# A change to a kernel

A Trainium2 kernel in raw Bass. Each change is traced through the code before it is run; then its result is given, and at the end why.

## The inputs

From the reference program:

~~~python
kernel_name = 'mk_prb_d1_jaxref_r8_0ba156'
~~~

The reference program's inputs, by name, type and shape:

~~~text
L0_attn_X: float32 [2, 1024, 256]
L0_attn_W_in: float32 [256, 768]
L0_attn_b_in: float32 [768]
L0_attn_W_out: float32 [256, 256]
L0_attn_b_out: float32 [256]
L0_attn_gamma: float32 [256]
L0_attn_beta: float32 [256]
L0_ffn_gate_w: float32 [16, 256]
L0_ffn_w_gate: float32 [16, 256, 176]
L0_ffn_w_up: float32 [16, 256, 176]
L0_ffn_w_down: float32 [16, 176, 256]
L0_ffn_sw_gate: float32 [256, 352]
L0_ffn_sw_up: float32 [256, 352]
L0_ffn_sw_down: float32 [352, 256]
~~~

## The kernel

This version passes the check below. Parts that the changes do not touch are left out, as marked.

~~~python
from contextlib import ExitStack
import concourse.bass as bass
from concourse import mybir
P = 128
TOKENS, D, BATCH = 2048, 256, 2
TILES = TOKENS // P
G = 4
GROUPS = TILES // G
TILES_B = TILES // BATCH
DC = D // P
ROT = D // 2
HALF = ROT // 2
E, TOP, CAP = 16, 4, 128
# ... lines 14 to 19 stand in the diff
IS = 352
SC = [P, P, IS - 2 * P]
ROW = D + E
SLOT_A, SLOT_B = 8, 16
# ... lines 24 to 27 left out
RANK_OFF = 64 - 15 / 32
# ... lines 29 to 36 stand in the diff
        ("D", 3, 0), ("D", 3, 1))
KEYS = ((), (0,), (1, 2), (3, 4), (5,), (6,), (7,), (8, 9), (10, 11), (12,), (13,), (14,), (15,), (), (), ())
SUMS = {9: 0, 14: 1}
M_BANK = ((5, 5), (4, 0))
# ... lines 41 to 51 left out
AX = mybir.AxisListType
C_ID = 0
# ... lines 54 to 59 left out
C_ALL = C_SPARE + 1
# ... lines 61 to 63 left out
H_IB = H_EXP + E
# ... lines 65 to 71 stand in the diff
            return ctx.enter_context(nc.sbuf_tensor(name, shape, dt))
        def sem(name):
            return ctx.enter_context(nc.semaphore(name))
        def sems(name, n):
            return [sem(f"{name}{i}") for i in range(n)]
        rows = nc.dram_tensor("rows", (TOKENS + CAP, ROW), F32, kind="Internal").ap()
        ysum = nc.dram_tensor("ysum", (TOKENS + CAP, D), F32, kind="Internal").ap()
        cst, hst = sb("cst", [P, C_ALL]), sb("hst", [P, H_ALL], F16)
        ident = cst[:, C_ID:C_ID + P]
# ... lines 81 to 98 stand in the diff
        k_all = yin = x_all
        xn_all = sb("xn_all", [P, TILES, XW])
# ... lines 101 to 108 left out
        zero = acc[:, :, :].rearrange("p b n -> p (b n)")[:, 0:ROW]
        cs, acol = sb("cs", [P, BATCH, 4]), sb("acol", [P, BATCH, DC])
        mx, left = sb("mx", [P, TILES, TOP + 8]), sb("left", [P, TILES, E])
        mask16 = sb("mask16", [P, TILES, E], F16)
        ex, em, wd = sb("ex", [P, TILES, E]), sb("em", [P, 3 * G, E]), sb("wd", [P, TILES, E])
        zsum, esum, einv = sb("zsum", [P, TILES]), sb("esum", [P, TILES]), sb("einv", [P, TILES])
# ... lines 115 to 117 left out
        one_junk = sb("one_junk", [P, 1])
        slot_e, idx = sb("slot_e", [P, E]), sb("idx", [P, E], I32)
        xg, eo = sb("xg", [P, G, ROW]), sb("eo", [P, G, D])
# ... lines 121 to 127 stand in the diff
        hot = home_b[:, :].bitcast(F16).rearrange("p (k n) -> p k n", k=2)
        n_a, n_b = G * SLOT_A * E, G * SLOT_B * E
        oa = hot[:, :, 0:n_a].rearrange("p k (t n) -> p k t n", t=G)
# ... lines 131 to 142 stand in the diff
            return ap.bitcast(F32)
# ... lines 144 to 158 stand in the diff
            sem(n) for n in ("mx_done", "left_done", "mask_done", "exs_done", "exp_done"))
        rank_done, ra_done, rb_done, hot_done, oat_done, oat_pool, table_done = (
            sem(n) for n in ("rank_done", "ra_done", "rb_done", "hot_done", "oat_done", "oat_pool", "table_done"))
        wd_chain, wd_done, tb_chain, spread_done, slot_done, idx_done = (
            sem(n) for n in ("wd_chain", "wd_done", "tb_chain", "spread_done", "slot_done", "idx_done"))
        xt_e, xgt_done, gu_done, silu_done, mid_done, d_done, eo_done, scat_done = (
            sem(n) for n in ("xt_e", "xgt_done", "gu_done", "silu_done", "mid_done", "d_done", "eo_done", "scat_done"))
        sh_done, sg_done, sm_done, hi_m, lo_m, dn_done, kept = (
            sem(n) for n in ("sh_done", "sg_done", "sm_done", "hi_m", "lo_m", "dn_done", "kept"))
        vsq_done, ksq_done, wp_done, w_done, prod_done, tab_done, acc_done = (
            sem(n) for n in ("vsq_done", "ksq_done", "wp_done", "w_done", "prod_done", "tab_done", "acc_done"))
        red_done, cs_done, comb_done, acol_done, aw_done, m_done, m_hi, m_lo = (
# ... lines 171 to 177 left out
        rows_v = rows.rearrange("(t p) d -> p t d", p=P)
        ysum_v = ysum.rearrange("(t p) d -> p t d", p=P)
        w_v = w_in.rearrange("(c p) n -> p c n", p=P)
# ... lines 181 to 184 left out
        def los_of(t):
            return t + 1 if t < 2 else 2 + t // 2
# ... lines 187 to 192 left out
        def _(sp):
# ... lines 194 to 201 left out
            def load_expert(e):
                j = e % G
                sp.dma_start(wgu[:, j, :, :], w_gu[e, :, :].rearrange("(c p) n -> p c n", p=P)).then_inc(ew_in[j], 16)
                sp.dma_start(wdn[:, j, 0, :], w_dn[e, 0:P, :]).then_inc(ew_in[j], 16)
                sp.dma_start(wdn[0:I2, j, 1, :], w_dn[e, P:I, :]).then_inc(ew_in[j], 16)
# ... lines 207 to 245 stand in the diff
                load_expert(e)
            sp.wait_ge(acc_done, TILES)
            sp.wait_ge(scat_done, 16 * E)
            for g in (2, 3, 0, 1):
                sp.dma_start(yin[:, g * G:(g + 1) * G, :], ysum_v[:, g * G:(g + 1) * G, :]).then_inc(y_in[g], 16)
            for t in range(0, 2 * G, 2):
                sp.wait_ge(ot_dve, min(t + 2, 5))
                if t >= G:
                    sp.wait_ge(ot_pool, (9, 11)[t // 2 - 2])
                sp.dma_start(out_v[:, t:t + 2, :], sh[:, t:t + 2, :]).then_inc(out_sent[t // 2], 16)
            for sent in out_sent:
# ... lines 257 to 262 stand in the diff
            pool.memset(minus_row[:, :], 0.0).then_inc(ones_set, 1)
            pool.memset(one_row[:, :], 1.0).then_inc(ones_set, 1)
            pool.memset(one_col[:, :], 1.0).then_inc(ones_set, 1)
            pool.memset(mx[:, :, 0:TOP], NO_LOGIT).then_inc(ones_set, 1)
            pool.memset(expo[:, :, 0], 0.5).then_inc(ones_set, 1)
# ... lines 268 to 273 stand in the diff
                pool.wait_ge(rr_done, k + 1)
                nc.gpsimd.tensor_tensor(vv[:, a:b], mv[:, a:b, 1], rr[:, a:b], ALU.mult).then_inc(v2_pool, 1)
                nc.gpsimd.tensor_scalar(nm[:, a:b], mv[:, a:b, 0], -1.0, 0.0, ALU.mult, ALU.add).then_inc(v2_pool, 1)
# ... lines 277 to 297 left out
            def tokens_half(g):
                pool.wait_ge(hot_done, 2 * g + 1)
                pool.wait_ge(table_done, g - 1)
# ... lines 301 to 310 stand in the diff
                pool.wait_ge(wq_done, 2)
                pool.wait_ge(bqc_done, 1)
                nc.gpsimd.tensor_copy(wqt[:, :, 0], bqc[:, :]).then_inc(wq_done, 1)
# ... lines 314 to 324 left out
            def weights(k):
                a, b = G * k, G * k + G
                pool.wait_ge(vsq_done, b)
                pool.wait_ge(ksq_done, b)
                nc.gpsimd.tensor_tensor(wprod[:, a:b], nrm[:, a:b, 0], nrm[:, a:b, 1], ALU.mult).then_inc(wp_done, 1)
                pool.wait_ge(wp_done, k + 1)
# ... lines 331 to 342 stand in the diff
                if e + 3 < E:
# ... lines 344 to 349 stand in the diff
                nc.gpsimd.tensor_tensor(sh[:, t, :], sh[:, t, :], yin[:, t, :], ALU.add).then_inc(ot_pool, 1)
# ... lines 351 to 358 left out
                add_y(t)
# ... lines 360 to 366 stand in the diff
            nc.scalar.activation(one_junk[:, :], one_col[:, :], ACT.Exp).then_inc(table_set, 1)
            def weights_hi(k, cs_, n, after):
                act.wait_ge(wf_done, after)
# ... lines 370 to 380 left out
            def keep_keys(i):
                act.wait_ge(k_done, i + 1)
                nc.scalar.activation(k_all[:, i, :], bank[4 + i % 2][:, 0:D], ACT.Copy).then_inc(k_kept, 1)
# ... lines 384 to 393 left out
            def square(t, keys):
                if t >= 2:
                    act.wait_ge(ksq_done if keys else vsq_done, t - 1)
                if keys:
# ... lines 398 to 403 stand in the diff
            hi_one(1)
            for t in range(TILES):
# ... lines 406 to 415 left out
                for i in KEY_STEPS[t] if t != 2 else ():
# ... lines 417 to 436 stand in the diff
                g, c = q // 3, q % 3
                n, k = SC[c], q % 2
                if q >= 2:
                    act.wait_ge(sm_done, q - 1)
                act.wait_ge(sh_done, q + 1)
                nc.scalar.activation(sg[0:n, k, :], bank[pair][0:n, :], ACT.Silu).then_inc(sg_done, 1)
# ... lines 443 to 454 left out
            def silu(e):
# ... lines 456 to 459 left out
                nc.scalar.activation(sil[:, k, 0, :], bank[k][:, 0:P], ACT.Silu).then_inc(silu_done, 1)
                nc.scalar.activation(sil[0:I2, k, 1, :], bank[k][0:I2, 2 * P:3 * P], ACT.Silu).then_inc(silu_done, 1)
            def weigh(e):
                j = e % G
                if e >= G:
                    act.wait_ge(scat_done, 16 * (e - G + 1))
                act.wait_ge(d_done, e + 1)
                nc.scalar.activation(eo[:, j, :], bank[5][:, 0:D], ACT.Copy, scale=xg[:, j, D + e:D + e + 1]).then_inc(eo_done, 1)
            def scaled_out(b):
                act.wait_ge(acol_done, 2 * b + 2)
                act.wait_ge(mix_in, 32)
                for c in range(DC):
                    nc.scalar.activation(aw[:, b, c, :], wo[:, c, :], ACT.Copy, scale=acol[:, b, c:c + 1]).then_inc(aw_done, 1)
# ... lines 473 to 478 stand in the diff
            shared(0, 0)
# ... lines 480 to 486 left out
            for e in range(E):
                last = FILL[e - 1] if e else ("S", 0, 1)
# ... lines 489 to 515 left out
        def _(dve):
# ... lines 517 to 570 left out
            def one_hots(g):
# ... lines 572 to 583 left out
                nc.vector.tensor_tensor(oa[:, k, :, :].rearrange("p t (a e) -> p t a e", e=E), ra[:, :, :].unsqueeze(2).to_broadcast([P, G, SLOT_A, E]),
                                        iota_a.unsqueeze(1).to_broadcast([P, G, SLOT_A, E]), ALU.is_equal).then_inc(hot_done, 1)
# ... lines 586 to 594 stand in the diff
                dve.wait_ge(wd_chain, 5 * k + 1)
                nc.vector.tensor_reduce(esum[:, a:b], em[:, 0:n, :], axis=AX.X, op=ALU.add).then_inc(wd_chain, 1)
                dve.wait_ge(wd_chain, 5 * k + 3)
                nc.vector.scalar_tensor_tensor(esum[:, a:b], zsum[:, a:b], 1e-20, esum[:, a:b], ALU.mult, ALU.add).then_inc(wd_chain, 1)
                dve.wait_ge(wd_chain, 5 * k + 4)
                nc.vector.reciprocal(einv[:, a:b], esum[:, a:b]).then_inc(wd_chain, 1)
                dve.wait_ge(wd_chain, 5 * k + 5)
                nc.vector.tensor_tensor(wd[:, a:b, :], em[:, 0:n, :], einv[:, a:b].unsqueeze(2).to_broadcast([P, n, E]), ALU.mult).then_inc(wd_done, 1)
            def fold(c, cols, row):
                n = cols.stop - cols.start
# ... lines 605 to 628 stand in the diff
                nc.vector.tensor_tensor(wkvr_s[:, c, 1, 0:VR], wf[:, c, 0:VR], f(wkvr_s[:, c, 0, 0:VR]), ALU.subtract).then_inc(wlo_done, 1)
# ... lines 630 to 638 stand in the diff
                if t % 2 == 0 and t // 2 + 1 < TILES // 2:
                    lo_pair(t // 2 + 1)
                if t == 0:
                    dve.wait_ge(whi_done, 3)
                    nc.vector.tensor_tensor(wkvr_s[:, :, 1, VR:VRK], wf[:, :, VR:VRK], f(wkvr_s[:, :, 0, VR:VRK]), ALU.subtract).then_inc(klo_done, 1)
                if t == 3:
# ... lines 645 to 666 stand in the diff
            dve.wait_ge(tb_chain, 1)
            nc.vector.tensor_reduce(tb[:, :], diag[:, :, :], axis=AX.X, op=ALU.add).then_inc(tb_chain, 1)
            dve.wait_ge(tb_chain, 2)
            nc.vector.tensor_tensor(spread[:, :, :], tb[:, :].unsqueeze(1).to_broadcast([P, SLOT_A, SLOT_B]),
                                    cst[:, C_ASEL:C_ASEL + SLOT_A].unsqueeze(2).to_broadcast([P, SLOT_A, SLOT_B]), ALU.mult).then_inc(spread_done, 1)
            dve.wait_ge(slot_done, 1)
# ... lines 673 to 678 stand in the diff
# ... lines 679 to 685 left out
            def keep(n):
# ... lines 687 to 690 left out
                nc.vector.tensor_tensor(sh[:, pair, :], sh[:, pair, :], bank[unit_bank(n)][:, :].rearrange("p (j n) -> p j n", j=2), ALU.add).then_inc(kept, 1)
            def gated(e):
# ... lines 693 to 698 stand in the diff
# ... lines 699 to 724 left out
            def columns(b):
# ... lines 726 to 734 stand in the diff
            dve.wait_ge(pads_saved, 32)
            dve.wait_ge(zero_set, 2)
# ... lines 737 to 742 stand in the diff
                    columns(SUMS[e - 1])
                if e - 2 in SUMS:
# ... lines 745 to 750 left out
                if q is not None:
# ... lines 752 to 763 stand in the diff
# ... lines 764 to 791 left out
# ... lines 792 to 800 stand in the diff
                for c in range(DC):
                    nc.tensor.matmul(dst, shift[:, c, :], wi[:, c, cols], start=c == 0, stop=False)
# ... lines 803 to 815 stand in the diff
                    if c == 0:
                        pe.wait_ge(pow_done, 2)
                    last = nc.tensor.transpose(bank[t][:, c * P:(c + 1) * P], xn_all[:, t, c * P:(c + 1) * P], ident)
                last.then_inc(t_done, 1)
            def turn_pair(u):
                pe.wait_ge(norm_done, 2 * u)
                pe.wait_ge(lo_done, 1 if u == 1 else u)
                for j in range(2):
                    for c in range(DC):
                        last = nc.tensor.transpose(bank[(u + 1) % 2][:, (j * DC + c) * P:(j * DC + c + 1) * P], xn_all[:, 2 * u + j, c * P:(c + 1) * P], ident)
# ... lines 826 to 836 left out
            def keys(i):
                if i == 0:
                    pe.wait_ge(klo_done, 1)
                if i >= 2:
                    pe.wait_ge(k_kept, i - 1)
                for c in range(DC):
                    last = mm3(bank[4 + i % 2][:, 0:D], xt_all[:, i, 0, c, :], xt_all[:, i, 1, c, :], wkvr_s[:, c, 0, VR:VRK], wkvr_s[:, c, 1, VR:VRK],
                               c == 0, c == DC - 1)
                last.then_inc(k_done, 1)
# ... lines 846 to 860 left out
            def table(g):
                pe.wait_ge(hot_done, 2 * g + 2)
                for j in range(G):
# ... lines 864 to 870 left out
                    last = nc.tensor.matmul(bank[6][:, 0:E * SLOT_B], oat[:, g % 2, j, :], ob[:, g % 2, j, :], start=t == 0, stop=t == TILES - 1)
# ... lines 872 to 874 left out
# ... lines 875 to 880 stand in the diff
# ... lines 881 to 897 left out
            def shared_half(q, pair, k):
                g, c = q // 3, q % 3
                n = SC[c]
                for d in range(DC):
                    xr = xt_all[:, g * G:(g + 1) * G, :, d, :]
                    cols = slice(k * IS + c * P, k * IS + c * P + n)
                    last = mm3(bank[pair + k][0:n, :].rearrange("p (t n) -> p t n", n=P), sw_s[:, d, 0, cols], sw_s[:, d, 1, cols],
                               xr[:, :, 0, :], xr[:, :, 1, :], d == 0, d == DC - 1)
                return last
            def shared(q, pair):
                shared_half(q, pair, 0)
                shared_half(q, pair, 1).then_inc(sh_done, 1)
# ... lines 910 to 930 left out
            def turn_rows(e):
                pe.wait_ge(gath[e % G], 16 * (e // G + 1))
                if e == 0:
                    pe.wait_ge(k_kept, TILES)
                else:
                    pe.wait_ge(xgt_done, e)
                for c in range(DC):
                    last = nc.tensor.transpose(bank[4][:, c * P:(c + 1) * P], xg[:, e % G, c * P:(c + 1) * P], ident)
                last.then_inc(xt_e, 1)
            def gate_up(e):
# ... lines 941 to 945 left out
                for q, (lo_, n) in enumerate(((0, P), (P, P), (2 * P, UP2 + I2))):
                    for c in range(DC):
                        last = nc.tensor.matmul(bank[k][0:n, q * P:(q + 1) * P], wgu[:, j, c, lo_:lo_ + n], xgt[:, k, c, :], start=c == 0, stop=c == DC - 1)
                last.then_inc(gu_done, 1)
            def down(e):
# ... lines 951 to 954 left out
# ... lines 955 to 961 stand in the diff
                for q in range(4):
                    last = nc.tensor.matmul(bank[4][:, q:q + 1], acc[:, b, q * P:(q + 1) * P], one_col[:, :], start=True, stop=True)
# ... lines 964 to 970 left out
            def mixing(b, c):
                pe.wait_ge(aw_done, DC * (b + 1))
                pe.wait_ge(wq_done, 3)
                if b == 0:
# ... lines 975 to 983 stand in the diff
# ... lines 984 to 987 left out
# ... lines 988 to 1010 stand in the diff
# ... lines 1011 to 1053 left out
def kernel(L0_attn_X, L0_attn_W_in, L0_attn_b_in, L0_attn_W_out, L0_attn_b_out, L0_attn_gamma, L0_attn_beta,
# ... lines 1055 to 1058 left out
    order = np.concatenate([np.arange(0, ROT, 2), np.arange(1, ROT, 2), np.arange(ROT, D)])
# ... lines 1060 to 1066 stand in the diff
    sw = np.concatenate([np.asarray(L0_ffn_sw_gate), np.asarray(L0_ffn_sw_up)], axis=1)
    gamma, beta = np.asarray(L0_attn_gamma)[turned], np.asarray(L0_attn_beta)[turned]
# ... lines 1069 to 1072 left out
    trig = np.concatenate([cos, -cos, -sin, -sin], axis=1).astype(np.float32)
    p = np.arange(P)
    same = (p[:, None] % HALF) == (p[None, :] % HALF)
    consts = np.zeros((P, C_ALL), np.float32)
# ... lines 1077 to 1083 left out
    halfs = np.zeros((P, H_ALL), np.float16)
    halfs[:, H_TRI:H_TRI + P] = (p[:, None] < p[None, :]) / 16 - 64 * np.eye(P)
    halfs[:, H_ONE:H_ONE + P] = 1 / 16
    halfs[:, H_EXP:H_EXP + E] = (p[:, None] % E) == np.arange(E)[None, :]
    halfs[:, H_IB:H_IB + SLOT_B * E] = np.repeat(np.arange(SLOT_B) / 16 - 15 / 32, E)[None, :]
# ... lines 1089 to 1098 stand in the diff
    nc = bacc.Bacc("TRN2", target_bir_lowering=False, num_devices=1)
# ... lines 1100 to 1108 left out
~~~

## The check

Each version is built for the chip and then run in the instruction-level simulator with its race detector on. The run must end, and the outputs must be finite and agree with the reference within bounds. A version can fail by a data race, a semaphore race, a deadlock, NaN or inf, wrong values, a read of memory that it has not written, or a refusal by the build. The simulator fills memory that was never written with NaN and refuses most reads of bytes that still belong to an earlier tile.

## Change 1, to the kernel above

~~~diff
--- before.py
+++ after.py
@@ -14,6 +14,7 @@
 I = 176
 I2 = I - P
 UP2 = 64
+IP = 96
 GU = 2 * P + UP2 + I2
 VR = D + E
 VRK = VR + D
@@ -29,8 +30,8 @@
 ROUND = 12582912.0
 LOADS = ((0, 2), (2, 4), (4, 8), (8, 12), (12, 16))
 ROOTS = ((0, 2), (2, 4), (4, 6), (6, 8), (8, 12), (12, 16))
-KEY_STEPS = ((),) * 2 + ((0,), ()) + tuple((t - 3,) for t in range(4, TILES))
-KEYS_IN = 13
+KEY_STEPS = ((), (), (0,), (), (1,), (), (2,), (), (3,), (4,), (), (5,), (6,), (), (), (7,))
+KEYS_IN = 8
 CHOSEN, NO_LOGIT = -3e38, 3e38
 FILL = (("S", 0, 2), ("D", 0, 0), ("D", 0, 1), ("S", 1, 0), ("S", 1, 1), ("S", 1, 2), ("D", 1, 0), ("D", 1, 1),
         ("S", 2, 0), ("S", 2, 1), ("S", 2, 2), ("D", 2, 0), ("D", 2, 1), ("S", 3, 0), ("S", 3, 1), ("S", 3, 2),
@@ -65,7 +66,7 @@
 H_IA = H_IB + SLOT_B * E
 H_OFF = H_IA + SLOT_A * E
 H_ALL = H_OFF + 1
-def layer(nc, x, w_in, bias, b_out, wq_t, w_out, gb, gam_row, w_gu, w_dn, sw_gu, sw_last, sw_d, trig, consts, halfs, out):
+def layer(nc, x, w_in, bias, b_out, wq_t, w_out, gb, gam_row, bet_row, w_gu, w_dn, sw_gu, sw_last, sw_d, trig, consts, halfs, out):
     ctx = ExitStack()
     with ctx:
         def sb(name, shape, dt=F32):
@@ -81,18 +82,17 @@
         tri16, one16, exp16 = hst[:, H_TRI:H_TRI + P], hst[:, H_ONE:H_ONE + P], hst[:, H_EXP:H_EXP + E]
         iota_b = hst[:, H_IB:H_IB + SLOT_B * E].rearrange("p (b e) -> p b e", e=E)
         iota_a = hst[:, H_IA:H_IA + SLOT_A * E].rearrange("p (a e) -> p a e", e=E)
-        gb_cols = sb("gb_cols", [P, 2 * DC])
-        gam, bet = gb_cols[:, 0:DC], gb_cols[:, DC:2 * DC]
+        gb_cols = sb("gb_cols", [P, 3 * DC])
+        gam, bet, bq = gb_cols[:, 0:DC], gb_cols[:, DC:2 * DC], gb_cols[:, 2 * DC:3 * DC]
         bout_row = sb("bout_row", [1, D])
         one_col, expo = sb("one_col", [P, 1]), sb("expo", [P, G, 2])
         one_row, minus_row = sb("one_row", [1, P]), sb("minus_row", [1, P])
         last_gam, shift = sb("last_gam", [P, P]), sb("shift", [P, DC, P])
-        r_last = sb("r_last", [P, E])
         wkvr_s = sb("wkvr_s", [P, DC, 2, VRK], F32R)
         sw_s = sb("sw_s", [P, DC, 2, 2 * IS], F32R)
         swd_s = sb("swd_s", [P, 3, 2, D], F32R)
         wqt, wo, aw = sb("wqt", [P, DC, D]), sb("wo", [P, DC, D]), sb("aw", [P, BATCH, DC, D])
-        bqc = sb("bqc", [P, DC])
+        bqc, bqs = sb("bqc", [P, DC]), sb("bqs", [P, DC])
         trg = sb("trg", [P, TILES_B, D])
         wgu, wdn = sb("wgu", [P, G, DC, GU]), sb("wdn", [P, G, 2, D])
         x_all = sb("x_all", [P, TILES, D])
@@ -121,7 +121,7 @@
         xgt, sil, mid = sb("xgt", [P, 2, DC, P]), sb("sil", [P, 2, 2, P]), sb("mid", [P, 2, 2, P])
         smid_s = sb("smid_s", [P, 3, 2, G * P], F32R)
         home_a, home_b = sb("home_a", [P, 4 * G * P]), sb("home_b", [P, 8 * D])
-        wi = home_a[:, 0:DC * (VRK + D)].rearrange("p (c n) -> p c n", c=DC)
+        wi = home_a[:, 0:DC * VRK].rearrange("p (c n) -> p c n", c=DC)
         sg = home_a[:, 0:2 * G * P].rearrange("p (k n) -> p k n", k=2)
         smid = home_a[:, 2 * G * P:4 * G * P].rearrange("p (k n) -> p k n", k=2)
         wf = home_b[:, 0:DC * VRK].rearrange("p (c n) -> p c n", c=DC)
@@ -131,12 +131,15 @@
         oat = hot[:, :, n_a:2 * n_a].rearrange("p k (t n) -> p k t n", t=G)
         ob = hot[:, :, 2 * n_a:2 * n_a + n_b].rearrange("p k (t n) -> p k t n", t=G)
         ph = home_b[:, :].rearrange("p (j n) -> p j n", j=4)
-        w_flat = wgu[:, :, :, :].rearrange("p j c n -> p (j c n)")
-        sw = w_flat[:, 0:4 * IS].rearrange("p (c n) -> p c n", c=DC)
-        sw_b = w_flat[:, 4 * IS:6 * IS]
-        swd = w_flat[:, 6 * IS:6 * IS + 3 * D].rearrange("p (c n) -> p c n", c=3)
-        gam_b = eo[:, G - 1, :]
-        bin_row = eo[:, :, :].rearrange("p j n -> p (j n)")[0:1, 0:3 * D]
+        t_flat, a_flat = trg[:, :, :].rearrange("p t n -> p (t n)"), aw[:, :, :, :].rearrange("p b c n -> p (b c n)")
+        sw = t_flat[:, 0:4 * IS].rearrange("p (c h n) -> p c h n", c=DC, h=2)
+        swd = t_flat[:, 4 * IS:4 * IS + 2 * D].rearrange("p (c n) -> p c n", c=2)
+        sw_b = a_flat[:, 0:2 * IS].rearrange("p (h n) -> p h n", h=2)
+        swd_2 = a_flat[:, 2 * IS:2 * IS + D]
+        sw_v = sw_s[:, :, :, :].rearrange("p c k (h n) -> p c k h n", h=2)
+        gam_b, bet_b = eo[:, G - 1, :], eo[:, G - 2, :]
+        bin_row = eo[:, :, :].rearrange("p j n -> p (j n)")[0:1, 0:2 * D]
+        warm = sil[:, :, :, :].rearrange("p k h n -> p (k h n)")[:, 0:2 * P]
         m_s = wkvr_s[:, :, :, :].rearrange("p c h n -> p (c h n)")[:, 0:BATCH * DC * 2 * D].rearrange("p (b c h n) -> p b c h n", b=BATCH, c=DC, h=2)
         bank = [ctx.enter_context(nc.psum_tensor(f"bank{i}", [P, 512], F32)) for i in range(8)]
         def f(ap):
@@ -144,15 +147,17 @@
         x_in = sems("x_in", len(LOADS))
         id_in, cst_in, gb_in, vr_in, kq_in, sw_in, gr_in, mix_in, trg_in = (
             sem(n) for n in ("id_in", "cst_in", "gb_in", "vr_in", "kq_in", "sw_in", "gr_in", "mix_in", "trg_in"))
+        tails_set = sem("tails_set")
         zero_set, ones_set, table_set, pads_saved, ysum_set, xn_saved, wd_saved = (
             sem(n) for n in ("zero_set", "ones_set", "table_set", "pads_saved", "ysum_set", "xn_saved", "wd_saved"))
         ew_in, gath = sems("ew_in", G), sems("gath", G)
         bn_done, ag_done, ve_done, rr_done, vv_done, v2_done, v2_pool, pow_done, first_done, norm_done = (
             sem(n) for n in ("bn_done", "ag_done", "ve_done", "rr_done", "vv_done", "v2_done", "v2_pool", "pow_done", "first_done", "norm_done"))
-        bias_in, rl_in = sem("bias_in"), sem("rl_in")
+        bias_in, wd_pool, mb_done = sem("bias_in"), sem("wd_pool"), sem("mb_done")
+        sh_chain, warm_set = sem("sh_chain"), sem("warm_set")
         gl_done, sv_done, wf_done, whi_done, wlo_done, klo_done, bq_done, bqc_done, wq_done = (
             sem(n) for n in ("gl_done", "sv_done", "wf_done", "whi_done", "wlo_done", "klo_done", "bq_done", "bqc_done", "wq_done"))
-        swf_done, sw_hi, sw_lo = sem("swf_done"), sem("sw_hi"), sem("sw_lo")
+        swf_done, sw_hi, sw_lo, swd_hi, swd_lo = (sem(n) for n in ("swf_done", "sw_hi", "sw_lo", "swd_hi", "swd_lo"))
         t_done, hi_done, lo_done, vr_done, v_kept, k_done, k_kept = (
             sem(n) for n in ("t_done", "hi_done", "lo_done", "vr_done", "v_kept", "k_done", "k_kept"))
         mx_done, left_done, mask_done, exs_done, exp_done = (
@@ -207,39 +212,42 @@
             load_x(0)
             sp.dma_start(wi[:, :, 0:VR], w_v[:, :, 0:VR]).then_inc(vr_in, 16)
             load_x(1)
-            sp.dma_start(wi[:, :, VR:VRK + D], w_v[:, :, VR:VRK + D]).then_inc(kq_in, 16)
+            sp.dma_start(wi[:, :, VR:VRK], w_v[:, :, VR:VRK]).then_inc(kq_in, 16)
             load_x(2)
             load_x(3)
             sp.dma_start(cst[:, P:C_ALL], consts[:, P:C_ALL]).then_inc(cst_in, 16)
             sp.dma_start(hst[:, :], halfs).then_inc(cst_in, 16)
             load_x(4)
-            sp.dma_start(sw[:, :, :], sw_gu.rearrange("(c p) n -> p c n", p=P)).then_inc(sw_in, 16)
-            sp.dma_start(sw_b[:, :], sw_last.partition_broadcast(P)).then_inc(sw_in, 16)
-            sp.dma_start(swd[:, 0:2, :], sw_d[0:2 * P, :].rearrange("(c p) n -> p c n", p=P)).then_inc(sw_in, 16)
-            sp.dma_start(swd[0:SC[2], 2, :], sw_d[2 * P:IS, :]).then_inc(sw_in, 16)
+            sp.dma_start(t_flat[:, 0:4 * IS].rearrange("p (c n) -> p c n", c=DC), sw_gu.rearrange("(c p) n -> p c n", p=P)).then_inc(sw_in, 16)
+            sp.dma_start(a_flat[:, 0:2 * IS], sw_last.partition_broadcast(P)).then_inc(sw_in, 16)
+            sp.dma_start(swd[:, :, :], sw_d[0:2 * P, :].rearrange("(c p) n -> p c n", p=P)).then_inc(sw_in, 16)
+            sp.dma_start(swd_2[0:SC[2], :], sw_d[2 * P:IS, :]).then_inc(sw_in, 16)
             sp.dma_start(wqt[:, :, :], wq_t.rearrange("(c p) n -> p c n", p=P)).then_inc(gr_in, 16)
             sp.dma_start(gam_b, gam_row.partition_broadcast(P)).then_inc(gr_in, 16)
+            sp.dma_start(bet_b, bet_row.partition_broadcast(P)).then_inc(gr_in, 16)
             save_xn(0)
             sp.dma_start(ysum[0:TOKENS, :], x_rows).then_inc(ysum_set, 16)
             sp.wait_ge(zero_set, 1)
             sp.dma_start(rows[TOKENS:TOKENS + CAP, :], zero).then_inc(pads_saved, 16)
             sp.dma_start(ysum[TOKENS:TOKENS + CAP, :], zero[:, 0:D]).then_inc(pads_saved, 16)
             save_xn(1)
-            sp.dma_start(trg[:, :, :], trig.rearrange("(t p) c -> p t c", p=P)).then_inc(trg_in, 16)
+            sp.wait_ge(tails_set, 3)
+            load_expert(0)
+            load_expert(1)
             sp.dma_start(wo[:, :, :], w_out.rearrange("(c p) n -> p c n", p=P)).then_inc(mix_in, 16)
             sp.dma_start(bout_row[:, :], b_out).then_inc(mix_in, 16)
             save_xn(2)
             save_xn(3)
-            sp.wait_ge(wd_done, 1)
-            sp.dma_start(rows_v[:, 0:3 * G, D:ROW], wd[:, 0:3 * G, :]).then_inc(wd_saved, 16)
-            sp.wait_ge(sw_lo, 4)
-            sp.wait_ge(sw_hi, 4)
-            load_expert(0)
-            load_expert(1)
-            sp.wait_ge(wd_done, 2)
-            sp.dma_start(rows_v[:, 3 * G:TILES, D:ROW], wd[:, 3 * G:TILES, :]).then_inc(wd_saved, 16)
             load_expert(2)
             load_expert(3)
+            sp.wait_ge(wd_pool, 1)
+            sp.dma_start(rows_v[:, 0:3 * G, D:ROW], wd[:, 0:3 * G, :]).then_inc(wd_saved, 16)
+            sp.wait_ge(wd_done, 1)
+            sp.dma_start(rows_v[:, 3 * G:TILES, D:ROW], wd[:, 3 * G:TILES, :]).then_inc(wd_saved, 16)
+            sp.wait_ge(sw_hi, 3)
+            sp.wait_ge(sw_lo, 3)
+            sp.wait_ge(swd_lo, 2)
+            sp.dma_start(trg[:, :, :], trig.rearrange("(t p) c -> p t c", p=P)).then_inc(trg_in, 16)
             for e in range(G, E):
                 sp.wait_ge(gu_done, e - G + 1)
                 sp.wait_ge(d_done, e - G + 1)
@@ -257,6 +265,7 @@
                 sp.wait_ge(sent, 16)
         @block.gpsimd
         def _(pool):
+            pool.memset(warm, 1.1875).then_inc(warm_set, 1)
             pool.memset(zero, 0.0).then_inc(zero_set, 1)
             pool.memset(last_gam[:, :], 0.0).then_inc(ones_set, 1)
             pool.memset(shift[:, :, :], 0.0).then_inc(ones_set, 1)
@@ -268,6 +277,9 @@
             pool.memset(expo[:, :, 1], -0.5).then_inc(ones_set, 1)
             pool.wait_ge(ones_set, 8)
             pool.memset(minus_row[:, 0:1], -1.0).then_inc(ones_set, 1)
+            pool.memset(einv[:, 0:3 * G], -1.0).then_inc(tails_set, 1)
+            pool.memset(mid[:, :, 1, :], 0.0).then_inc(tails_set, 1)
+            pool.memset(wdn[:, :, 1, :], 0.0).then_inc(tails_set, 1)
             pool.memset(acc[:, :, :].rearrange("p b n -> p (b n)")[:, ROW:], 0.0).then_inc(zero_set, 1)
             def spread_of(k):
                 a, b = ROOTS[k]
@@ -301,10 +313,32 @@
                 for j in (2, 3):
                     t = G * g + j
                     nc.gpsimd.tensor_scalar(oat[:, g % 2, j, :], oa[:, g % 2, j, :], cst[:, C_TOK + t:C_TOK + t + 1], 0.0, ALU.mult, ALU.add).then_inc(oat_pool, 1)
+            def shares(a, b):
+                n = b - a
+                pool.wait_ge(tails_set, 3)
+                pool.wait_ge(exp_done, 1)
+                pool.wait_ge(mask_done, b // G)
+                both = left[:, a:b, :].rearrange("p t (k n) -> p t k n", k=2)
+                nc.gpsimd.tensor_tensor(both[:, :, 0, :], ex[:, a:b, 0:8], ex[:, a:b, 8:16], ALU.add).then_inc(sh_chain, 1)
+                nc.gpsimd.tensor_tensor(em[:, 0:n, :], ex[:, a:b, :], mask16[:, a:b, :], ALU.mult).then_inc(sh_chain, 1)
+                pool.wait_ge(sh_chain, 2)
+                nc.gpsimd.tensor_tensor(both[:, :, 1, :], em[:, 0:n, 0:8], em[:, 0:n, 8:16], ALU.add).then_inc(sh_chain, 1)
+                for k, m in enumerate((4, 2, 1)):
+                    pool.wait_ge(sh_chain, 3 + k)
+                    nc.gpsimd.tensor_tensor(both[:, :, :, 0:m], both[:, :, :, 0:m], both[:, :, :, m:2 * m], ALU.add).then_inc(sh_chain, 1)
+                pool.wait_ge(sh_chain, 6)
+                nc.gpsimd.tensor_scalar(zsum[:, a:b], both[:, :, 0, 0], 1e-20, 0.0, ALU.mult, ALU.add).then_inc(sh_chain, 1)
+                pool.wait_ge(sh_chain, 7)
+                nc.gpsimd.tensor_tensor(esum[:, a:b], zsum[:, a:b], both[:, :, 1, 0], ALU.add).then_inc(sh_chain, 1)
+                pool.wait_ge(sh_chain, 8)
+                nc.gpsimd.tensor_tensor(zsum[:, a:b], esum[:, a:b], einv[:, a:b], ALU.pow).then_inc(sh_chain, 1)
+                pool.wait_ge(sh_chain, 9)
+                nc.gpsimd.tensor_tensor(wd[:, a:b, :], em[:, 0:n, :], zsum[:, a:b].unsqueeze(2).to_broadcast([P, n, E]), ALU.mult).then_inc(wd_pool, 1)
+            shares(0, 3 * G)
             tokens_half(2)
             tokens_half(3)
             def query_weights():
-                pool.wait_ge(gr_in, 32)
+                pool.wait_ge(bq_done, 1)
                 nc.gpsimd.tensor_tensor(wqt[:, :, :], wqt[:, :, :], gam_b.unsqueeze(1).to_broadcast([P, DC, D]), ALU.mult).then_inc(wq_done, 1)
                 pool.wait_ge(wq_done, 1)
                 nc.gpsimd.tensor_tensor(wqt[:, :, 1:D], wqt[:, :, 1:D], wqt[:, :, 0:1].to_broadcast([P, DC, D - 1]), ALU.subtract).then_inc(wq_done, 1)
@@ -331,12 +365,11 @@
                 nc.gpsimd.tensor_tensor(wtok[:, a:b], wprod[:, a:b], expo[:, :, 1], ALU.pow).then_inc(w_done, 1)
             pool.wait_ge(xn_saved, 16 * GROUPS)
             pool.wait_ge(pads_saved, 32)
+            pool.wait_ge(ysum_set, 16)
+            pool.wait_ge(wd_saved, 32)
             pool.wait_ge(idx_done, 1)
-            pool.wait_ge(wd_saved, 32)
             for e in range(3):
                 gather(e)
-            query_weights()
-            pool.wait_ge(ysum_set, 16)
             for e in range(E):
                 if e in WEIGHTS:
                     weights(WEIGHTS[e])
@@ -344,6 +377,8 @@
                     gather(e + 3)
                 if e:
                     scatter(e - 1)
+                if e == 2:
+                    query_weights()
             scatter(E - 1)
             def add_y(t):
                 pool.wait_ge(y_in[t // G], 16)
@@ -360,7 +395,6 @@
         @block.scalar
         def _(act):
             act.dma_start(gb_cols[:, :], gb).then_inc(gb_in, 16)
-            act.dma_start(r_last[:, :], w_in[0, D:VR].partition_broadcast(P)).then_inc(rl_in, 16)
             act.dma_start(bin_row, bias).then_inc(bias_in, 16)
             act.dma_start(cst[:, 0:P], consts[:, 0:P]).then_inc(id_in, 16)
             act.wait_ge(ones_set, 8)
@@ -398,6 +432,10 @@
                     nc.scalar.activation(junk[:, t % 2, :], k_all[:, t, :], ACT.Square, accum_out=nrm[:, t, 0:1]).then_inc(ksq_done, 1)
                 else:
                     nc.scalar.activation(junk[:, 2 + t % 2, :], vr_all[:, t, 0:D], ACT.Square, accum_out=nrm[:, t, 1:2]).then_inc(vsq_done, 1)
+            def shared_weights_hi(c):
+                act.wait_ge(swf_done, c + 1)
+                cols = slice(c * P, c * P + SC[c])
+                nc.scalar.activation(sw_v[:, :, 0, :, cols], sw[:, :, :, cols], ACT.Copy).then_inc(sw_hi, 1)
             weights_hi(0, 1, slice(0, VR), 2)
             hi_one(0)
             weights_hi(1, 0, slice(0, VR), 3)
@@ -417,20 +455,20 @@
                     keep_keys(i)
                 if t in (7, 11):
                     tokens_of((t - 7) // 4)
-                if t == 9:
-                    act.wait_ge(sw_in, 64)
-                    nc.scalar.activation(swd_s[:, 0:2, 0, :], swd[:, 0:2, :], ACT.Copy).then_inc(sw_hi, 1)
-                    nc.scalar.activation(swd_s[0:SC[2], 2, 0, :], swd[0:SC[2], 2, :], ACT.Copy).then_inc(sw_hi, 1)
-                if t in (5, 8):
-                    c = (t - 5) // 3
-                    act.wait_ge(swf_done, c + 1)
-                    nc.scalar.activation(sw_s[:, c, 0, :], sw[:, c, :], ACT.Copy).then_inc(sw_hi, 1)
+                if t == 5:
+                    shared_weights_hi(0)
                 if t == 12:
                     exps(0, 3 * G, 0)
-            keep_keys(KEYS_IN)
+            for i in range(KEYS_IN, KEYS_IN + 3):
+                keep_keys(i)
             tokens_of(3)
-            for i in range(KEYS_IN + 1, TILES):
+            for i in range(KEYS_IN + 3, TILES):
                 keep_keys(i)
+            shared_weights_hi(1)
+            shared_weights_hi(2)
+            act.wait_ge(sw_in, 64)
+            nc.scalar.activation(swd_s[:, 0:2, 0, :], swd[:, :, :], ACT.Copy).then_inc(swd_hi, 1)
+            nc.scalar.activation(swd_s[0:SC[2], 2, 0, :], swd_2[0:SC[2], :], ACT.Copy).then_inc(swd_hi, 1)
             act.wait_ge(table_set, 1)
             nc.scalar.activation(one_junk[:, :], one_col[:, :], ACT.Silu).then_inc(table_set, 1)
             def shared(q, pair):
@@ -473,6 +511,8 @@
             def mix_hi(b, c):
                 act.wait_ge(k_done, TILES)
                 act.wait_ge(m_done, b * DC + c + 1)
+                if c == 0:
+                    act.wait_ge(mb_done, b + 1)
                 nc.scalar.activation(m_s[:, b, c, 0, :], bank[M_BANK[b][c]][:, 0:D], ACT.Copy).then_inc(m_hi, 1)
             for t in range(2):
                 square(t, False)
@@ -586,9 +626,10 @@
                 dve.wait_ge(rb_done, g + 1)
                 nc.vector.tensor_tensor(ob[:, k, :, :].rearrange("p t (b e) -> p t b e", e=E), rb[:, :, :].unsqueeze(2).to_broadcast([P, G, SLOT_B, E]),
                                         iota_b.unsqueeze(1).to_broadcast([P, G, SLOT_B, E]), ALU.is_equal).then_inc(hot_done, 1)
-            def weights(a, b, k):
-                n = b - a
-                dve.wait_ge(exp_done, k + 1)
+            def weights(a, b):
+                n, k = b - a, 0
+                dve.wait_ge(wd_pool, 1)
+                dve.wait_ge(exp_done, 2)
                 dve.wait_ge(mask_done, b // G)
                 nc.vector.tensor_tensor(em[:, 0:n, :], ex[:, a:b, :], mask16[:, a:b, :], ALU.mult).then_inc(wd_chain, 1)
                 nc.vector.tensor_reduce(zsum[:, a:b], ex[:, a:b, :], axis=AX.X, op=ALU.add).then_inc(wd_chain, 1)
@@ -605,24 +646,34 @@
                 nc.vector.scalar_tensor_tensor(wf[:, c, cols], wi[:, c, cols], gam[:, c:c + 1], row[:, 0:n], ALU.mult, ALU.subtract).then_inc(wf_done, 1)
             def shared_fold(c):
                 dve.wait_ge(sw_in, 64)
-                nc.vector.tensor_tensor(sw[:, c, :], sw[:, c, :], sw_b[:, :], ALU.subtract).then_inc(swf_done, 1)
+                cols = slice(c * P, c * P + SC[c])
+                nc.vector.tensor_tensor(sw[:, :, :, cols], sw[:, :, :, cols], sw_b[:, :, cols].unsqueeze(1).to_broadcast([P, DC, 2, SC[c]]),
+                                        ALU.subtract).then_inc(swf_done, 1)
             def shared_rest(c):
                 dve.wait_ge(sw_hi, c + 1)
-                nc.vector.tensor_tensor(sw_s[:, c, 1, :], sw[:, c, :], f(sw_s[:, c, 0, :]), ALU.subtract).then_inc(sw_lo, 1)
+                cols = slice(c * P, c * P + SC[c])
+                nc.vector.tensor_tensor(sw_v[:, :, 1, :, cols], sw[:, :, :, cols], f(sw_v[:, :, 0, :, cols]), ALU.subtract).then_inc(sw_lo, 1)
             def down_rest():
-                dve.wait_ge(sw_hi, 4)
-                nc.vector.tensor_tensor(swd_s[:, 0:2, 1, :], swd[:, 0:2, :], f(swd_s[:, 0:2, 0, :]), ALU.subtract).then_inc(sw_lo, 1)
-                nc.vector.tensor_tensor(swd_s[0:SC[2], 2, 1, :], swd[0:SC[2], 2, :], f(swd_s[0:SC[2], 2, 0, :]), ALU.subtract).then_inc(sw_lo, 1)
+                dve.wait_ge(swd_hi, 2)
+                nc.vector.tensor_tensor(swd_s[:, 0:2, 1, :], swd[:, :, :], f(swd_s[:, 0:2, 0, :]), ALU.subtract).then_inc(swd_lo, 1)
+                nc.vector.tensor_tensor(swd_s[0:SC[2], 2, 1, :], swd_2[0:SC[2], :], f(swd_s[0:SC[2], 2, 0, :]), ALU.subtract).then_inc(swd_lo, 1)
+            def query_bias():
+                dve.wait_ge(gr_in, 48)
+                pq = ph[:, 3, :].rearrange("p (c n) -> p c n", c=DC)
+                nc.vector.tensor_tensor(pq, wqt[:, :, :], bet_b.unsqueeze(1).to_broadcast([P, DC, D]), ALU.mult).then_inc(bq_done, 1)
+                dve.wait_ge(bq_done, 1)
+                nc.vector.tensor_reduce(bqs[:, :], pq, axis=AX.X, op=ALU.add).then_inc(bq_done, 1)
+                dve.wait_ge(bq_done, 2)
+                nc.vector.tensor_tensor(bqc[:, :], bqs[:, :], bq, ALU.add).then_inc(bqc_done, 1)
             stats(0, 2)
             first_tiles()
             stats(2, 4)
             dve.wait_ge(gb_in, 16)
-            dve.wait_ge(rl_in, 16)
             dve.wait_ge(vr_in, 16)
-            nc.vector.tensor_tensor(wf[:, :, D:VR], wi[:, :, D:VR], r_last[:, :].unsqueeze(1).to_broadcast([P, DC, E]), ALU.subtract).then_inc(wf_done, 1)
-            dve.wait_ge(sv_done, 1)
+            dve.wait_ge(sv_done, 2)
+            nc.vector.tensor_tensor(wf[:, :, D:VR], wi[:, :, D:VR], bank[7][:, 0:E].unsqueeze(1).to_broadcast([P, DC, E]), ALU.subtract).then_inc(wf_done, 1)
             fold(1, slice(0, D), bank[5])
-            dve.wait_ge(sv_done, 2)
+            dve.wait_ge(sv_done, 3)
             fold(0, slice(0, D), bank[6])
             for k, c in enumerate((1, 0)):
                 dve.wait_ge(whi_done, k + 1)
@@ -630,9 +681,9 @@
                 lo_one(k)
             stats(4, 6)
             dve.wait_ge(kq_in, 16)
-            dve.wait_ge(sv_done, 3)
+            dve.wait_ge(sv_done, 4)
             fold(1, slice(VR, VRK), bank[4])
-            dve.wait_ge(sv_done, 4)
+            dve.wait_ge(sv_done, 5)
             fold(0, slice(VR, VRK), bank[5])
             for t in range(TILES):
                 largest(t)
@@ -645,22 +696,16 @@
                     dve.wait_ge(cst_in, 32)
                 if t < 5:
                     stats(6 + 2 * t, 8 + 2 * t)
-                if t in (4, 7):
-                    shared_fold((t - 4) // 3)
-                if t in (7, 10):
-                    shared_rest((t - 7) // 3)
-                if t == 11:
-                    down_rest()
+                if t == 4:
+                    shared_fold(0)
+                if t == 7:
+                    shared_rest(0)
                 if t in (6, 10, 14):
                     one_hots((t - 6) // 4)
                 if t % G == G - 1:
                     choose(t // G)
-                if t == 13:
-                    weights(0, 3 * G, 0)
-            weights(3 * G, TILES, 1)
+            weights(3 * G, TILES)
             one_hots(3)
-            dve.wait_ge(bq_done, 1)
-            nc.vector.tensor_copy(bqc[:, :], bank[1][:, 0:DC]).then_inc(bqc_done, 1)
             dve.wait_ge(table_done, GROUPS)
             nc.vector.tensor_tensor(diag[:, :, :], bank[6][:, 0:E * SLOT_B].rearrange("p (b e) -> p b e", e=E),
                                     cst[:, C_EXP:C_EXP + E].unsqueeze(1).to_broadcast([P, SLOT_B, E]), ALU.mult).then_inc(tb_chain, 1)
@@ -673,6 +718,10 @@
             nc.vector.tensor_scalar(slot_e[:, :], bank[6][:, 256:256 + E], 0.0, cst[:, C_SPARE:C_SPARE + 1], ALU.is_equal, ALU.mult).then_inc(tb_chain, 1)
             dve.wait_ge(tb_chain, 3)
             nc.vector.scalar_tensor_tensor(idx[:, :], bank[6][:, 256:256 + E], -1.0, slot_e[:, :], ALU.add, ALU.add).then_inc(idx_done, 1)
+            for c in (1, 2):
+                shared_fold(c)
+            for c in (1, 2):
+                shared_rest(c)
             def shared_mid(q, pair):
                 n, k = SC[q % 3], q % 2
                 if q >= 2:
@@ -693,6 +742,8 @@
                 k = e % 2
                 if e >= 2:
                     dve.wait_ge(d_done, e - 1)
+                else:
+                    dve.wait_ge(tails_set, 3)
                 dve.wait_ge(silu_done, 2 * e + 2)
                 nc.vector.tensor_tensor(mid[:, k, 0, :], sil[:, k, 0, :], bank[k][:, P:2 * P], ALU.mult).then_inc(mid_done, 1)
                 nc.vector.tensor_tensor(mid[0:I2, k, 1, :], sil[0:I2, k, 1, :], bank[k][UP2:UP2 + I2, 2 * P:3 * P], ALU.mult).then_inc(mid_done, 1)
@@ -726,9 +777,15 @@
                 dve.wait_ge(comb_done, b + 1)
                 nc.vector.tensor_scalar(acol[:, b, 0:1], bank[5][:, 4:5], 0.5, None, ALU.add).then_inc(acol_done, 1)
                 nc.vector.tensor_scalar(acol[:, b, 1:2], cs[:, b, 1:2], 0.5, 0.5, ALU.mult, ALU.add).then_inc(acol_done, 1)
+            def add_bout(b):
+                dve.wait_ge(mix_in, 32)
+                dve.wait_ge(m_done, b * DC + 1)
+                row = bank[M_BANK[b][0]][0:1, 0:D]
+                nc.vector.tensor_tensor(row, row, bout_row[:, :], ALU.add).then_inc(mb_done, 1)
             def mix_lo(b, c):
                 dve.wait_ge(m_hi, b * DC + c + 1)
                 nc.vector.tensor_tensor(m_s[:, b, c, 1, :], bank[M_BANK[b][c]][:, 0:D], f(m_s[:, b, c, 0, :]), ALU.subtract).then_inc(m_lo, 1)
+            down_rest()
             shared_mid(0, 0)
             shared_lo(0)
             dve.wait_ge(table_done, GROUPS)
@@ -737,6 +794,8 @@
             for e in range(E):
                 last = FILL[e - 1] if e else ("S", 0, 1)
                 q = 3 * last[1] + last[2] if last[0] == "S" else None
+                if e - 2 in SUMS:
+                    add_bout(SUMS[e - 2])
                 if q is None:
                     keep(e - 1)
                 if e - 1 in SUMS:
@@ -752,12 +811,15 @@
                     shared_lo(q)
                 if e in SUMS:
                     sums(SUMS[e])
+                if e == 0:
+                    query_bias()
                 for i in KEYS[e]:
                     products(i)
                 for i in KEYS[e - 1] if e else ():
                     accumulate(i)
                 for i in KEYS[e]:
                     rotate(i)
+            add_bout(1)
             shared_mid(11, unit_bank(E - 1))
             nc.vector.reciprocal(s2[:, :], xn_all[:, :, INV]).then_inc(s2_done, 1)
             dve.wait_ge(s2_done, 1)
@@ -792,9 +854,9 @@
             mix(3 * G + 3)
         @block.tensor
         def _(pe):
-            pe.wait_ge(zero_set, 1)
+            pe.wait_ge(warm_set, 1)
             for _ in range(WARM_UP):
-                nc.tensor.matmul(bank[7][:, 0:ROW], zero[:, 0:P], zero, start=True, stop=True)
+                nc.tensor.matmul(bank[0][:, 0:2 * P], warm[:, 0:P], warm, start=True, stop=True)
             def last_row(dst, cols):
                 return nc.tensor.matmul(dst, last_gam[:, :], wi[:, 0, cols], start=True, stop=True)
             def last_row_and_bias(k, dst, cols):
@@ -803,13 +865,6 @@
                 if k == 0:
                     pe.wait_ge(bias_in, 16)
                 nc.tensor.matmul(dst, minus_row[:, :], bin_row[:, k * D:(k + 1) * D], start=False, stop=True).then_inc(sv_done, 1)
-            def query_bias():
-                for c in range(DC):
-                    dst = bank[1][:, c:c + 1]
-                    for k in range(DC):
-                        nc.tensor.matmul(dst, wi[:, k, VRK + c * P:VRK + (c + 1) * P], bet[:, k:k + 1], start=k == 0, stop=False)
-                    last = nc.tensor.matmul(dst, bin_row[:, 2 * D + c * P:2 * D + (c + 1) * P], one_row[0:1, 0:1], start=False, stop=True)
-                last.then_inc(bq_done, 1)
             def turn_one(t):
                 pe.wait_ge(first_done, t + 1)
                 for c in (1, 0):
@@ -875,6 +930,7 @@
             pe.wait_ge(gl_done, 3)
             pe.wait_ge(vr_in, 16)
             last_row(bank[5][:, 0:D], slice(0, D)).then_inc(sv_done, 1)
+            nc.tensor.matmul(bank[7][:, 0:E], one_row[:, :], wi[0:1, 0, D:VR], start=True, stop=True).then_inc(sv_done, 1)
             last_row_and_bias(0, bank[6][:, 0:D], slice(0, D))
             pe.wait_ge(id_in, 16)
             turn_one(0)
@@ -955,7 +1011,7 @@
                 else:
                     pe.wait_ge(eo_done, e)
                 nc.tensor.matmul(bank[5][:, 0:D], mid[:, k, 0, :], wdn[:, j, 0, :], start=True, stop=False)
-                nc.tensor.matmul(bank[5][:, 0:D], mid[0:I2, k, 1, :], wdn[0:I2, j, 1, :], start=False, stop=True).then_inc(d_done, 1)
+                nc.tensor.matmul(bank[5][:, 0:D], mid[0:IP, k, 1, :], wdn[0:IP, j, 1, :], start=False, stop=True).then_inc(d_done, 1)
             def reduce_tokens(b, e):
                 pe.wait_ge(acc_done, TILES_B * (b + 1))
                 pe.wait_ge(xgt_done, e + 2)
@@ -975,9 +1031,7 @@
                     pe.wait_ge(eo_done, 10 + c)
                 dst = bank[M_BANK[b][c]][:, 0:D]
                 for k in range(DC):
-                    last = nc.tensor.matmul(dst, wqt[:, k, c * P:(c + 1) * P], aw[:, b, k, :], start=k == 0, stop=k == DC - 1 and c > 0)
-                if c == 0:
-                    last = nc.tensor.matmul(dst, ident[0:1, :], bout_row[:, :], start=False, stop=True)
+                    last = nc.tensor.matmul(dst, wqt[:, k, c * P:(c + 1) * P], aw[:, b, k, :], start=k == 0, stop=k == DC - 1)
                 last.then_inc(m_done, 1)
             def mixed(t):
                 b, dst = t // TILES_B, bank[MIX_BANK[t]][:, 0:D]
@@ -988,23 +1042,27 @@
                 for d in range(DC):
                     last = mm3(dst, xt_all[:, t, 0, d, :], xt_all[:, t, 1, d, :], m_s[:, b, d, 0, :], m_s[:, b, d, 1, :], d == 0, d == DC - 1)
                 last.then_inc(att_done, 1)
+            keys(KEYS_IN)
+            keys(KEYS_IN + 1)
             table(2)
             rank(3)
-            keys(KEYS_IN)
-            pe.wait_ge(lo_done, los_of(TILES - 1))
-            query_bias()
+            keys(KEYS_IN + 2)
+            keys(KEYS_IN + 3)
             table(3)
-            for i in range(KEYS_IN + 1, TILES):
-                keys(i)
-            pe.wait_ge(sw_lo, 4)
-            shared_half(0, 0, 0)
-            pe.wait_ge(bqc_done, 1)
+            keys(KEYS_IN + 4)
+            keys(KEYS_IN + 5)
             pe.wait_ge(spread_done, 1)
             nc.tensor.matmul(bank[6][:, 256:256 + E], spread[:, :, :].rearrange("p a b -> p (a b)"), exp16, start=True, stop=True).then_inc(slot_done, 1)
-            shared_half(0, 0, 1).then_inc(sh_done, 1)
+            keys(KEYS_IN + 6)
+            keys(KEYS_IN + 7)
+            pe.wait_ge(sw_lo, 1)
+            pe.wait_ge(lo_done, los_of(TILES - 1))
+            shared(0, 0)
+            turn_rows(0)
             pe.wait_ge(v_kept, TILES)
+            pe.wait_ge(sw_lo, 2)
             shared(1, 2)
-            turn_rows(0)
+            pe.wait_ge(sw_lo, 3)
             for e in range(E):
                 if e == 0:
                     pe.wait_ge(sm_done, 1)
@@ -1060,7 +1118,7 @@
     turned = np.roll(np.arange(D), 1)
     w_in, b_in = np.asarray(L0_attn_W_in), np.asarray(L0_attn_b_in)
     q_cols, k_cols, v_cols = (order + k * D for k in range(3))
-    w_vrkq = np.concatenate([w_in[:, v_cols], np.asarray(L0_ffn_gate_w).T, w_in[:, k_cols], w_in[:, q_cols]], axis=1)
+    w_vrk = np.concatenate([w_in[:, v_cols], np.asarray(L0_ffn_gate_w).T, w_in[:, k_cols]], axis=1)
     w_gate, w_up = np.asarray(L0_ffn_w_gate), np.asarray(L0_ffn_w_up)
     gap = np.zeros((E, D, UP2 - I2), np.float32)
     w_gu = np.concatenate([w_gate[:, :, :P], w_up[:, :, :P], w_gate[:, :, P:], gap, w_up[:, :, P:]], axis=2)
@@ -1089,10 +1147,10 @@
     halfs[:, H_IA:H_IA + SLOT_A * E] = np.repeat(np.arange(SLOT_A), E)[None, :]
     halfs[:, H_OFF] = 16 * RANK_OFF
     ins = {
-        "x": L0_attn_X, "w_in": w_vrkq[turned, :],
-        "bias": np.concatenate([b_in[v_cols], b_in[k_cols], b_in[q_cols]])[None, :], "b_out": np.asarray(L0_attn_b_out)[None, :],
+        "x": L0_attn_X, "w_in": w_vrk[turned, :],
+        "bias": np.concatenate([b_in[v_cols], b_in[k_cols]])[None, :], "b_out": np.asarray(L0_attn_b_out)[None, :],
         "wq_t": w_in[turned, :][:, q_cols].T, "w_out": np.asarray(L0_attn_W_out)[order, :],
-        "gb": np.concatenate([a.reshape(DC, P).T for a in (gamma, beta)], axis=1), "gam_row": gamma,
+        "gb": np.concatenate([a.reshape(DC, P).T for a in (gamma, beta, b_in[q_cols])], axis=1), "gam_row": gamma, "bet_row": beta,
         "w_gu": w_gu, "w_dn": L0_ffn_w_down,
         "sw_gu": sw[turned, :], "sw_last": sw[D - 1, :], "sw_d": L0_ffn_sw_down, "trig": trig, "consts": consts, "halfs": halfs,
     }
~~~

### Trace

1. Hunks in order.
- `IP = 96` new; `KEY_STEPS`, `KEYS_IN = 8` reschedule keys.
- `layer` gains `bet_row`; `gb_cols` gains `bq`; `r_last` goes; `bqs` comes.
- `wi` shrinks. `sw`, `swd` move from `wgu` to `trg`; `sw_b`, `swd_2` move to `aw`. `bet_b` is `eo` slot 2, `gam_b` slot 3, `bin_row` slots 0-1. `warm` lies in `sil`.
- New semaphores: `tails_set`, `wd_pool`, `mb_done`, `sh_chain`, `warm_set`, `swd_hi`, `swd_lo`; `rl_in` goes.
- SP: experts load earlier, `trg` later, `wd` saves wait `wd_pool` and `wd_done` 1.
- Pool: tail memsets, `shares`, `query_weights` moved into the expert loop at `e == 2`.
- ACT: shared weights split by chunk; `mix_hi` waits `mb_done`.
- DVE: `weights` for the last group only, `query_bias`, `add_bout`, `sv_done` counts raised.
- PE: warm-up in bank 0, bank 7 row, `query_bias` removed, `down` contracts 96 rows, tail reordered.
- Host: q columns leave `w_in`; `gb` and `bet_row` change.

2. Do the aliases fit? `trg` is 8*256 = 2048 columns; `sw` takes 0:1408, `swd` 1408:1920. `aw` is 1024; `sw_b` takes 704, `swd_2` ends at 960. `wi` needs 1056 of 2048. All fit.

3. Is `trg` loaded over live shared weights? SP waits `sw_hi` 3, `sw_lo` 3, `swd_lo` 2. Those count three chunks high, three low, and two down parts low, and `down_rest` waits `swd_hi` 2. Every reader is covered. `aw` is overwritten after `acol_done`, which DVE raises in `columns`, later on its FIFO than `down_rest`, and ACT's own reads precede it. This closes on `act.wait_ge(acol_done, 2 * b + 2)`.

4. PE has no wait on `swd_lo`; are `swd_s` reads ordered? `down_rest()` stands before `shared_mid(0, 0)` and `shared_lo(0)` on DVE. The skill states VectorE is strict FIFO, and a down unit needs a `smid_s` that `shared_lo` produces. The PE wait itself is left out; no fault is shown.

5. `down` reads `mid[0:IP]` and `wdn[0:IP]`, with only rows 0:48 written by DVE and DMA. Rows 48:96 come from `pool.memset(mid[:, :, 1, :], 0.0)` and the `wdn` memset. DVE waits `tails_set` 3 for e of 0 and 1, and SP waits it before `load_expert(0)`. Three increments exist, so a count of 3 means all. Zero times zero adds nothing.

6. `sv_done`: PE gives 1 (bank 5), 2 (bank 7), 3 (bank 6), then two more. DVE waits 2, 3, 4, 5 in matching places. The bank 7 row is `one_row` times `wi[0:1, 0, D:VR]`, the row that `r_last` carried. `tensor_tensor` then has one PSUM input, which is legal. `one_row` is among the first eight `ones_set` memsets; the `gl_done` producer is left out.

7. `shares(0, 12)` by count: 1 and 2, wait 2, 3; three halving adds wait 3, 4, 5 and give 4, 5, 6; then 7, 8, 9 each behind its wait. The result is 1/(E + 1e-20 Z), as DVE computes. `left` is scratch after `mask_done` 3. DVE reuses `em` only after `wd_pool` 1. Its `wd_chain` waits with k = 0 are 1, 3, 4, 5, which match. Values hold.

8. Cycle in the tail? PE: keys 8, 9, table 2, rank 3, keys 10, 11, table 3. Key 11 needs `k_kept` 10; ACT keeps 8, 9, 10 before `tokens_of(3)`. Key 13 needs key 11 kept, which comes after `tokens_of(3)`; PE has by then issued rank 3, which the last one-hots need. SP issues experts 0-3 without waiting for an expert. No cycle shows.

9. `add_bout(0)` at e = 11 needs `m_done` 1, and `mix_lo` in the same iteration already depended on that. It adds the row `ident[0:1]` used to place. `mix_hi(b, 0)` waits `mb_done`. `add_bout(1)` follows the loop since 14 + 2 is past it. PE positions of `mixing` are left out.

10. `query_bias` uses `ph[:, 3, :]`, the bytes of `ob` with k = 1. DVE passed `dve.wait_ge(table_done, GROUPS)` first. It waits `gr_in` 48, all three loads. Pool waits `bq_done` 1 before changing `wqt`, so the product has read it.

11. `bet_b` in `eo` slot 2 is overwritten by `weigh(2)`, which needs `d_done` 3. That needs DVE's `mid_done` for expert 2, issued after `query_bias` at e = 0. Ordered.

12. `gam_b` in `eo` slot 3 is overwritten by `weigh(3)`: `eo[:, j, :]` with j = 3. Its reader is Pool's `query_weights`, `wqt * gam_b`. Is the read ordered before that write? In the old code `query_weights()` stood after the gathers of 0, 1, 2 and before the loop issued `gather(3)`. Expert 3 could not be transposed until `gath[3]`, so the read was placed ahead of it on Pool's queue.

13. New Pool order: e = 0 gives `gather(3)`; e = 1 gives `gather(4)`, `scatter(0)`; e = 2 gives `gather(5)`, `scatter(1)`, then `query_weights()`. So `gath[3]` no longer follows the read.
ACT side: `weigh(3)` waits only `d_done` 4, because `if e >= G:` skips `scat_done` for e = 3. Back from `d_done` 4: `down(3)` waits on `eo_done` 3, `mid` of expert 3, and `wdn` loaded with no Pool loop dependency; `gate_up(3)` needs `xgt` from `turn_rows(3)`, which needs `gath[3]`.
None of these waits on `wq_done`, `scat_done` for expert 1, or a gather issued after `query_weights()`. Pool may still sit behind `scatter(1)` while ACT reaches `weigh(3)`.

14. Could DVE tie them? `accumulate(0)` at DVE e = 2 needs Pool `weights(0)`, and expert 3's `mid` may follow it. `WEIGHTS` is left out; were group 0 first computed at Pool's e = 3, that would order the pair. At e of 2 or less, `weights` precedes `query_weights` and orders nothing. No printed line supplies the edge. PE's `wq_done` 3 wait is in `mixing`, around expert 10, far too late.

15. Weighing: values, counts, spaces and waits hold elsewhere. The remaining fault is Pool's read of `gam_b` against ACT's write of `eo[:, 3, :]` in `weigh(3)`, unordered by any shown semaphore. The forecast is a data race; the uncertainty is the unseen `WEIGHTS` and the left-out ACT and PE waits.

Verdict before the run: it fails with a data race (chance of passing: 33 in 100).

### Result

The version failed with a data race.

~~~text
RaceCondition: Single-core race (core 0)
WRITE(eo) without proper synchronization with prior op READ(eo) which is Pool instruction #84, but this WRITE is only synchronized with Pool instructions through #79.
Prior Instruction I-338 :  PL TensorTensor wait:S[bq_done]>=1 out=[dt.float32@wqt_set:[[512, 128], [1, 512]]] in=[dt.float32@wqt_set:[[512, 128], [1, 512]], dt.float32@eo_set+768:[[1024, 128], [0, 2], [1, 256]]] op=AluOpType.mult  update:S[wq_done]++1
Current Instruction I-721 : ACT Activation wait:S[d_done]>=4 out=[dt.float32@eo_set+768:[[1024, 128], [1, 256]]] in=[dt.float32@bank5_set:[[512, 128], [1, 256]], 0, dt.float32@xg_set+1075:[[1088, 128], [1, 1]], 0] func=ActivationFunctionType.Copy  update:S[eo_done]++1
~~~

## Trying a fix

Steps 12 and 13 found it: I-338, Pool #84, is the `gam_b` read in `query_weights`; I-721 is `weigh(3)` on ACT, overwriting `eo_set+768`. ACT's order covers Pool only through #79, so `weigh(3)` must wait for the product's `wq_done` increment.

~~~diff
--- before.py
+++ after.py
@@ -502,4 +502,6 @@
                 if e >= G:
                     act.wait_ge(scat_done, 16 * (e - G + 1))
+                if e == G - 1:
+                    act.wait_ge(wq_done, 1)
                 act.wait_ge(d_done, e + 1)
                 nc.scalar.activation(eo[:, j, :], bank[5][:, 0:D], ACT.Copy, scale=xg[:, j, D + e:D + e + 1]).then_inc(eo_done, 1)
~~~

The first `wq_done` increment comes from the instruction that reads `gam_b`, and the second and third are ordered after it, so a wait for 1 is sound. Pool needs `scatter(1)`, hence `weigh(1)`, and `query_bias` at e = 0, all earlier. The message names the read as the prior operation, so a cycle is unlikely. A left-out `weights` dependency or a later hidden fault around `add_bout` remains the main risk. Chance of passing: 77 in 100.

The patched version passed the check.

The run confirms that `weigh(3)` only lacked an edge to Pool's product; the patched version was not run on a chip. It cures the fault: ACT cannot write slot 3 before that product signals. It gives up the overlap of `weigh(3)` with a late product. That `scatter(1)` needs `weigh(1)` is a guess at the left-out `scatter` body. Calling `query_weights()` before `gather(3)` would restore the old order by another way; that was not run.

## Why change 1 failed

In the passing kernel `query_weights()` stood before the loop. Its own `pool.wait_ge(wq_done, 1)` completed the read before `gather(3)` was issued, and `turn_rows(3)` waits for that gather.

The rule is the race detector's: a write must be synchronized with prior reads of its bytes. The Trainium skill's architecture page calls unsynced concurrent access to the same memory a real hazard. If ACT went first on a chip, `wqt` would be scaled by expert output.

The trace in hindsight. The forecast was right, by the real cause. Steps 12 and 13 decided it, and both hold.

Step 14's doubt, whether the unprinted `WEIGHTS` ties the pair, is settled: the message finds no such edge. Steps 9 and 14 rest partly on left-out lines, the `mix_lo` call and what `accumulate` waits on.

Step 11 called slot 2 ordered, and the patched version passed with no wait added there.

To carry over. When a read of a buffer that is reused later is moved behind a DMA issue on the same queue, check whether that DMA's semaphore was what held back the later writer, and whether the writer's first trips skip its reuse wait.
